# A change to a kernel

A Trainium2 kernel in raw Bass. Each change is traced through the code before it is run; then its result is given, and at the end why.

## The inputs

The reference program's inputs, by name, type and shape:

~~~text
x: float32 [128, 128, 2048]
itok_B_0_15: int32 [128]
itok_B_8_3872: int32 [128]
L0_cond_weights: float32 [16, 128, 128]
L1_cond_log_dt: float32 [128]
L1_cond_C: float32 [128, 64, 2]
L1_cond_log_A_real: float32 [128, 64]
L1_cond_A_imag: float32 [128, 64]
L1_cond_D: float32 [128]
~~~

## The kernel

This version passes the check below. Parts that the changes do not touch are left out, as marked.

~~~python
import concourse.bass as bass
from concourse import mybir
from contextlib import ExitStack
B, H, T = 128, 128, 2048
P = 128
N = 64
NCOND = 16
CHUNK = 256
NSEG = 2
SEG = T // NSEG
NCH = SEG // CHUNK
NBLK = SEG // P
BANK = 512
NQ = SEG // BANK
SLOTS = 4
GROUPS = H // SLOTS
AHEAD = 4
ROWS_FIRST = B + AHEAD
SETUP = 2, 4, 19, 20, 28, 29
ROW_GROUPS = (B - AHEAD) // SLOTS
PAD = 1024
PIECE = 256
COPIES = 16
KROW = P + CHUNK
ROUND = 12582912.0
LOG2E = 1.4426950408889634
LN2 = (0.693359375, -2.12194440e-4)
TWO_PI = (6.28125, 1.9350051879882812e-3, 3.019915981956752e-7)
INV_2PI = 0.15915494309189535
SIN_SCALE = 6.283185
EXP_POLY = [1 / 5040, 1 / 720, 1 / 120, 1 / 24, 1 / 6, 0.5, 1.0, 1.0]
HIGH, LOW = 17, 16
NEXP = HIGH + LOW
NTRIG = 2 * NEXP
COL_P1, COL_P2, COL_Q1, COL_Q2 = 0, HIGH, 2 * HIGH, 2 * HIGH + LOW
COL_M, COL_R, COL_DP = NTRIG, NTRIG + 2, NTRIG + 4
NCOL = NTRIG + 5
HS = 16
C_EYE, C_SWAP, C_ONES, C_TAU, C_OFF, C_EXP, C_DELTA = 0, 128, 256, 384, 384 + NTRIG, 384 + 2 * NTRIG, 384 + 2 * NTRIG + NEXP
NCONST = C_DELTA + CHUNK
def s4d_program(nc, x, cond, length, weights, log_dt, c_in, log_a_real, a_imag, d_in, const_in, out):
    fp32, fp32r, int32, uint8 = mybir.dt.float32, mybir.dt.float32r, mybir.dt.int32, mybir.dt.uint8
    ALU = mybir.AluOpType
    ACT = mybir.ActivationFunctionType
    x1_dram = [nc.dram_tensor(f"x1_scratch{i}", (B, H * SEG + PAD), fp32, kind="Internal").ap() for i in range(NSEG)]
    k_dram = nc.dram_tensor("k_scratch", (H, COPIES, 3 * KROW), fp32, kind="Internal").ap()
    b_dram = nc.dram_tensor("b_scratch", (H, P, 4 * P), fp32, kind="Internal").ap()
    edge_dram = nc.dram_tensor("edge_scratch", (H, P, B), fp32, kind="Internal").ap()
    ctx = ExitStack()
    with ctx:
        def sb(name, shape, dt=fp32):
            return ctx.enter_context(nc.sbuf_tensor(name, shape, dt))
        def sem(name):
            return ctx.enter_context(nc.semaphore(name))
        views = ExitStack()
        tile_r = [views.enter_context(nc.sbuf_tensor(f"tile_r{i}", [P, SEG], fp32r)) for i in range(SLOTS)]
# ... lines 57 to 60 left out
        row_x = [sb(f"row_x{i}", [P, SEG]) for i in range(SLOTS)]
# ... lines 62 to 99 left out
        def early(name, shape):
            return set_up.enter_context(nc.sbuf_tensor(name, shape, fp32))
# ... lines 102 to 116 left out
        x_hi = [sb(f"x_hi{i}", [P, SEG], fp32r) for i in range(2)]
        x_lo = [sb(f"x_lo{i}", [P, SEG], fp32r) for i in range(2)]
        w_hi = [sb(f"w_hi{i}", [P, P], fp32r) for i in range(2)]
        w_lo = [sb(f"w_lo{i}", [P, P], fp32r) for i in range(2)]
        bank = [ctx.enter_context(nc.psum_tensor(f"bank{i}", [P, BANK], fp32)) for i in range(8)]
# ... lines 122 to 132 left out
        row_halved = sem("row_halved")
        row_split = sem("row_split")
        row_made = sem("row_made")
# ... lines 136 to 170 left out
        u_ready = sem("u_ready")
        s_made = sem("s_made")
        s_ready = sem("s_ready")
        s_half = sem("s_half")
        s_split = sem("s_split")
        y_made = sem("y_made")
        y_seen = sem("y_seen")
        y_taken = sem("y_taken")
# ... lines 179 to 193 left out
        def row_groups(eng, group, *setup):
            group(0)
            for first, last, share in zip((1,) + SETUP, SETUP + (GROUPS,), setup + (None,)):
                with eng.Fori(first, last) as g:
                    group(g)
                if share:
                    share()
            for g in range(GROUPS, ROWS_FIRST // SLOTS):
                group(g)
        def channel_groups(eng, group):
            group(0, 0, True)
            with eng.Fori(1, ROW_GROUPS - 1) as g:
                group(g, 0, True)
            group(ROW_GROUPS - 1, 0, True)
            for g in range(ROW_GROUPS, GROUPS):
                group(g, 0, False)
            with eng.Fori(GROUPS, NSEG * GROUPS - 1) as g:
                group(g, 1, False)
            group(NSEG * GROUPS - 1, 1, False)
        def later(g, j, seg, d):
            k, gd = g * SLOTS + (j + d), g + (j + d) // SLOTS
            if isinstance(g, int):
                if k >= NSEG * H:
                    return None
                seg = k // H
            return seg, k, gd
        def states_before(seg, k):
            return k * NCH if seg == 0 else k * (NCH - 1) + H
        def splits_before(seg, k):
            return k * (NCH - 1) if seg == 0 else k * NCH - H
        def mats_before(seg, k):
            return k * 2 if seg == 0 else k + H
        def e_before(seg, k):
            return k * 3
        block = ctx.enter_context(nc.Block())
        NSETUP = 7
        @block.sync
        def _(sp):
# ... lines 232 to 239 left out
            sp.dma_start(d_bc[:, :], d_in.rearrange("(a h) -> a h", a=1).to_broadcast([P, H])).then_inc(consts_in, 16)
            def load_row(n, j, seg, b):
                if not (isinstance(n, int) and n < SLOTS):
                    sp.wait_ge(row_made, n * NQ - (SLOTS - 1) * NQ)
                sp.dma_start(row_x[j][:, :], x[bass.ds(b, 1), :, seg * SEG:(seg + 1) * SEG].rearrange("a c t -> (a c) t")).then_inc(x_loaded[j], 16)
            def rows(g, seg):
                for j in range(SLOTS):
                    n = g * SLOTS + j
                    load_row(n, j, seg, n if seg == 0 else n - B)
            def load_x1(seg, k, j, gd):
                if isinstance(k, int) and k % H == 0:
                    for i in range(SLOTS):
                        sp.wait_ge(x1_stored[i], 16 * (B // SLOTS) * (seg + 1))
                if not (isinstance(k, int) and k < SLOTS):
                    sp.wait_ge(x2_stored[j], gd * 16)
                sp.dma_start(tile[j], x1_dram[seg][:, bass.ds(k * SEG - seg * H * SEG, SEG)]).then_inc(x1_loaded[j], 16)
            def store_kernel(k, j):
                i = j % 2
                sp.wait_ge(k_ready, k + 1)
                sp.dma_start(k_dram[bass.ds(k, 1), :, :].rearrange("a s w -> (a s) w"), k_rows[i][:, :, :].rearrange("s n w -> s (n w)")).then_inc(k_stored[i], 16)
            def load_toeplitz(seg, k, j, gd):
                if seg == 0:
                    sp.wait_ge(k_stored[j % 2], gd * 32 + (j // 2 + 1) * 16)
                else:
                    sp.wait_ge(y_made, k * NQ - 3 * NQ)
                row = k_dram[bass.ds(k - seg * H, 1), 0:1, 0:1]
                for n, dst, first in ((1, t_hi[j][:, :].bitcast(fp32), 0), (2, t_lo[j][:, :].bitcast(fp32), 0), (0, toep[j][:, :], P)):
                    skewed = bass.AP(row.tensor, row.offset + (n * KROW + first), [[3 * KROW + P // COPIES, COPIES], [1, P // COPIES], [1, CHUNK - first]])
                    sp.dma_start(dst, skewed).then_inc(toep_loaded[j], 16)
            def store_x2(seg, k, j):
                sp.wait_ge(y_taken, k * NQ + NQ)
                sp.dma_start(out[:, bass.ds(k - seg * H, 1), seg * SEG:(seg + 1) * SEG].rearrange("b a t -> b (a t)"), tile[j]).then_inc(x2_stored[j], 16)
            def load_edge(k, j):
                i = j % 2
                if isinstance(k, int) and k < H + 2:
                    sp.wait_ge(edge_saved[i], 16 * (H // 2))
                else:
                    sp.wait_ge(y_made, k * NQ - NQ)
                sp.dma_start(edge[i][:, :], edge_dram[bass.ds(k - H, 1), :, :].rearrange("a n b -> (a n) b")).then_inc(edge_loaded[i], 16)
            def store_b(k, j):
                sp.wait_ge(b_ready, k + 1)
                sp.dma_start(b_dram[bass.ds(k, 1), :, :].rearrange("a s n -> (a s) n"), b_mat[j][:, :, :, :].bitcast(fp32).rearrange("s h a n -> s (h a n)")).then_inc(b_stored[j], 16)
            def load_b(k, j):
                if isinstance(k, int) and k < H + SLOTS:
                    sp.wait_ge(b_stored[j], 16 * GROUPS)
                sp.wait_ge(y_made, k * NQ - 3 * NQ)
                sp.dma_start(b_mat[j][:, :, :, :].bitcast(fp32).rearrange("s h a n -> s (h a n)"), b_dram[bass.ds(k - H, 1), :, :].rearrange("a s n -> (a s) n")).then_inc(b_loaded[j], 16)
            rows(0, 0)
            with sp.Fori(1, SETUP[-1] + 1) as g:
                rows(g, 0)
            sp.wait_ge(pads_zeroed, 2)
            for k in range(2):
                store_kernel(k, k)
                store_b(k, k)
            with sp.Fori(SETUP[-1] + 1, GROUPS) as g:
                rows(g, 0)
            for g in range(GROUPS, ROWS_FIRST // SLOTS):
                rows(g, 1)
            load_toeplitz(0, 0, 0, 0)
            sp.wait_ge(par_ready, 1)
            for k in range(3):
                load_x1(0, k, k, 0)
            for n in range(ROWS_FIRST, ROWS_FIRST + 3):
                load_row(n, n % SLOTS, 1, n - B)
            def channels(g, seg, with_rows):
                for j in range(SLOTS):
                    k = g * SLOTS + j
                    after, then, third = (later(g, j, seg, d) for d in (1, 2, 3))
                    j1, j2, j3 = ((j + d) % SLOTS for d in (1, 2, 3))
                    if after and after[0] == 0:
                        load_toeplitz(0, k + 1, j1, after[2])
                    if then and then[0] == 1:
                        load_toeplitz(1, k + 2, j2, then[2])
                    if third and third[0] == 1:
                        load_b(k + 3, j3)
                    if with_rows and not (isinstance(g, int) and k + 3 >= B - AHEAD):
                        load_row(k + ROWS_FIRST + 3, j3, 1, k + AHEAD + 3)
                    if after and after[0] == 0 and not (isinstance(k, int) and k == 0):
                        store_b(k + 1, j1)
                    if then and then[0] == 0:
                        store_kernel(k + 2, j2)
                    if third:
                        load_x1(third[0], third[1], j3, third[2])
                    if seg == 0:
                        sp.wait_ge(s_ready, states_before(0, k) + NCH)
                        sp.dma_start(edge_dram[bass.ds(k, 1), :, :].rearrange("a n b -> (a n) b"), edge[j % 2][:, :]).then_inc(edge_saved[j % 2], 16)
                    if then and then[0] == 1:
                        load_edge(k + 2, j2)
                    store_x2(seg, k, j)
            channel_groups(sp, channels)
            for j in range(SLOTS):
                sp.wait_ge(x2_stored[j], 16 * NSEG * GROUPS)
        @block.gpsimd
        def _(pool):
            done = [0]
            def link(ins):
                done[0] += 1
                ins.then_inc(pool_step, 1)
                pool.wait_ge(pool_step, done[0])
            for i in range(2):
                pool.memset(k_rows[i][:, :, CHUNK:KROW], 0.0).then_inc(pads_zeroed, 1)
# ... lines 341 to 344 left out
            def bc(ap, k):
                return ap.unsqueeze(2).to_broadcast([P, HS, k])
# ... lines 347 to 368 left out
            def make_e(seg, k, j):
                if not (isinstance(k, int) and k < SLOTS):
                    pool.wait_ge(y_made, k * NQ - 3 * NQ)
                    pool.wait_ge(e_ready, e_before(seg, k))
                if seg == 0:
# ... lines 374 to 391 left out
            def split_row(m, j):
                i = j % 2
                pool.wait_ge(row_halved, m + 1)
                pool.tensor_tensor(w_lo[i][:, :], w_sel[j][:, :], w_hi[i][:, :].bitcast(fp32), ALU.subtract)
                for at in range(0, SEG, PIECE):
                    cols = slice(at, at + PIECE)
                    last = pool.tensor_tensor(x_lo[i][:, cols], row_x[j][:, cols], x_hi[i][:, cols].bitcast(fp32), ALU.subtract)
                last.then_inc(row_split, 1)
            for m in range(2):
                split_row(m, m)
            def channels(g, with_rows):
                for j in range(SLOTS):
                    make_e(0, g * SLOTS + j, j)
                    if with_rows or j < 2:
                        split_row(g * SLOTS + (j - 2), (j + 2) % SLOTS)
            with pool.Fori(1, ROW_GROUPS) as g:
# ... lines 408 to 414 left out
        def _(act):
            def base_sines():
                act.wait_ge(base_arg, 1)
                nc.scalar.activation(trig_out[:, :, :], trig_arg[:, :, :], ACT.Sin, scale=SIN_SCALE).then_inc(base_trig, 1)
            def pick_w(n, j):
                if isinstance(n, int) and n == 0:
                    act.wait_ge(w_ready, 1)
                if not (isinstance(n, int) and n < SLOTS):
                    act.wait_ge(row_made, n * NQ - (SLOTS - 1) * NQ)
                which = act.value_load(cond_sb[0:1, bass.ds(n, 1)], min_val=0, max_val=NCOND - 1)
                nc.scalar.activation(w_sel[j][:, :], w_all[:, bass.ds(which, 1), :].rearrange("c k d -> c (k d)"), ACT.Copy).then_inc(w_picked, 1)
            def halve_x(m, j, q):
                i, n, cols = j % 2, m + ROWS_FIRST, slice(q * BANK, (q + 1) * BANK)
                if q == 0:
                    act.wait_ge(x_loaded[j], n * 4 + (16 - j * 4))
                ins = nc.scalar.activation(x_hi[i][:, cols], row_x[j][:, cols], ACT.Copy)
                if q == NQ - 1:
                    ins.then_inc(row_halved, 1)
            def condition_of(m):
                return act.value_load(cond_sb[0:1, bass.ds(m + ROWS_FIRST, 1)], min_val=0, max_val=NCOND - 1)
            def halve_w(m, j, which):
                n = m + ROWS_FIRST
                act.wait_ge(row_made, n * NQ - NQ)
                w = w_all[:, bass.ds(which, 1), :].rearrange("c k d -> c (k d)")
                nc.scalar.activation(w_sel[j][:, :], w, ACT.Copy)
                nc.scalar.activation(w_hi[j % 2][:, :], w, ACT.Copy)
            def take_row(n, j, q, from_bank):
                if q == 0 and not (isinstance(n, int) and n < SLOTS):
                    act.wait_ge(x1_stored[j], n * 4 - j * 4)
                act.wait_ge(row_made, n * NQ + (q + 1))
                nc.scalar.activation(row_y[j][:, q * BANK:(q + 1) * BANK], from_bank[:, :], ACT.Copy).then_inc(row_taken, 1)
            def store_row(n, j, seg, b):
                act.wait_ge(row_taken, n * NQ + NQ)
                act.dma_start(x1_dram[seg][bass.ds(b, 1), 0:H * SEG].rearrange("a (h t) -> (a h) t", t=SEG), row_y[j][:, :]).then_inc(x1_stored[j], 16)
            def rows(g):
                for j in range(SLOTS):
                    n = g * SLOTS + j
                    for q in range(NQ):
                        take_row(n, j, q, bank[(j % 2) * NQ + q])
                        if q == 0:
                            pick_w(n + 2, (j + 2) % SLOTS)
                    if isinstance(g, int) and g >= GROUPS:
                        store_row(n, j, 1, n - B)
                    else:
                        store_row(n, j, 0, n)
            def keep_parameters():
                act.wait_ge(turned_done, 5)
                for n, dst in enumerate((ar_t[:, :], f_t[:, :], table[:, :, COL_M], table[:, :, COL_M + 1])):
                    last = nc.scalar.activation(dst, bank[4][:, n * P:(n + 1) * P], ACT.Copy)
                last.then_inc(turned_kept, 1)
                nc.scalar.activation(ck_all[:, :, 0], bank[5][:, 0:P], ACT.Copy).then_inc(turned_kept, 1)
            def make_sines(half):
                act.wait_ge(sin_arg, H // HS)
                part = table[:, half * (H // 2):(half + 1) * (H // 2), 0:NTRIG]
                nc.scalar.activation(part, part, ACT.Sin, scale=SIN_SCALE).then_inc(sin_done, 1)
            def keep_b(k, j):
                act.wait_ge(gen_made, k + 1)
                act.wait_ge(k_made, k + 1)
                if not (isinstance(k, int) and k < SLOTS):
                    act.wait_ge(b_stored[j], k * 4 - j * 4)
                nc.scalar.activation(b_hi[j], b_part, ACT.Copy).then_inc(b_half, 1)
            def halve_e(seg, k, j):
                act.wait_ge(e_ready, e_before(seg, k) + 3)
                nc.scalar.activation(e_hi[j][:, :], e_mat[j][:, :], ACT.Copy).then_inc(e_half, 1)
            def first_matrices(k):
                for e in ((0, 1), (2,))[k]:
                    halve_e(0, e, e)
                keep_b(k, k)
            act.wait_ge(consts_in, 16 * (NSETUP + 1))
            act.wait_ge(w_in, 32)
            nc.scalar.activation(eye_r[:, :], eye, ACT.Copy).then_inc(eye_made, 1)
            pick_w(0, 0)
            pick_w(1, 1)
            row_groups(act, rows, base_sines, keep_parameters, lambda: make_sines(0), lambda: make_sines(1), lambda: first_matrices(0), lambda: first_matrices(1))
            def keep_u(k, j, q):
                act.wait_ge(u_made, k * NQ + (q + 1))
                blocks = t_bank[q][:, :].rearrange("s (k b) -> s k b", b=B)
                nc.scalar.activation(u_odd[j % 2][:, 2 * q:2 * q + 2, :], blocks[:, 1::2, :], ACT.Copy)
                nc.scalar.activation(u_hi[j % 2][:, 4 * q:4 * q + 4, :], blocks, ACT.Copy).then_inc(u_half, 1)
            def keep_s(seg, k, j, c):
                made = states_before(seg, k) + c
                act.wait_ge(s_made, made)
                if c == NCH and not (isinstance(k, int) and k < 2):
                    act.wait_ge(edge_saved[j % 2], k * 8 - j % 2 * 8)
                dst = edge[j % 2] if c == NCH else state[c]
                nc.scalar.activation(dst[:, :], s_bank[j % 2][:, (c - 1) * P:c * P], ACT.Copy).then_inc(s_ready, 1)
                if c < NCH:
                    act.wait_ge(s_ready, made)
                    nc.scalar.activation(s_hi[c][:, :], state[c][:, :], ACT.Copy).then_inc(s_half, 1)
            def halve_edge(k, j, gd):
                act.wait_ge(edge_loaded[j % 2], gd * 32 + (j // 2 + 1) * 16 - 16 * H // 2)
                act.wait_ge(y_made, k * NQ)
                nc.scalar.activation(s_hi[0][:, :], edge[j % 2][:, :], ACT.Copy).then_inc(s_half, 1)
            for q in range(NQ):
                keep_u(0, 0, q)
            halve_w(0, 0, condition_of(0))
            for q in range(NQ):
                halve_x(0, 0, q)
            def channels(g, seg, with_rows):
                for j in range(SLOTS):
                    k = g * SLOTS + j
                    j1, j2 = (j + 1) % SLOTS, (j + 2) % SLOTS
                    after, then, third = (later(g, j, seg, d) for d in (1, 2, 3))
                    if seg == 1:
                        halve_edge(k, j, g)
                    next_row = with_rows and not (isinstance(g, int) and k + 1 >= B - AHEAD)
                    if next_row:
                        which = condition_of(k + 1)
                    keep_s(seg, k, j, 1)
                    if next_row:
                        halve_w(k + 1, j1, which)
                        halve_x(k + 1, j1, 0)
                    if after:
                        keep_u(k + 1, j1, 0)
                    keep_s(seg, k, j, 2)
                    if after:
                        keep_u(k + 1, j1, 1)
                    keep_s(seg, k, j, 3)
                    if with_rows:
                        take_row(k + ROWS_FIRST, j, 0, row_bank)
                    if next_row:
                        halve_x(k + 1, j1, 1)
                    if then and then[0] == 0:
                        keep_b(k + 2, j2)
                    if third:
                        halve_e(third[0], k + 3, (j + 3) % SLOTS)
                    if seg == 0:
                        keep_s(seg, k, j, NCH)
                    if with_rows:
                        take_row(k + ROWS_FIRST, j, 1, row_bank)
                        store_row(k + ROWS_FIRST, j, 1, k + AHEAD)
            channel_groups(act, channels)
        @block.vector
        def _(dve):
            done = [0]
            def link(ins):
                done[0] += 1
                ins.then_inc(dve_step, 1)
                dve.wait_ge(dve_step, done[0])
            v = nc.vector
# ... lines 555 to 586 left out
            def complex_mult(o_re, o_im, a_re, a_im, b_re, b_im, conj=False):
                link(v.tensor_tensor(w0, a_re, b_re, ALU.mult))
                link(v.tensor_tensor(w1, a_im, b_im, ALU.mult))
                link(v.tensor_tensor(o_re, w0, w1, ALU.add if conj else ALU.subtract))
                link(v.tensor_tensor(w0, a_im, b_re, ALU.mult))
                link(v.tensor_tensor(w1, a_re, b_im, ALU.mult))
                link(v.tensor_tensor(o_im, w0, w1, ALU.subtract if conj else ALU.add))
# ... lines 594 to 618 left out
            dve.sem_inc(decay_done, 1)
            def mats(seg, k, j):
                i, p = j % 2, par[j]
                dve.wait_ge(par_ready, k + 1)
                if seg == 0 and not (isinstance(k, int) and k < 2):
                    dve.wait_ge(gen_made, k - 1)
                if not (isinstance(k, int) and k < 4):
                    dve.wait_ge(y_made, k * NQ - 3 * NQ)
                def pairs(dst, col):
                    return v.tensor_tensor(dst[:, :].rearrange("p (a n) -> p a n", a=2), halves[:, :].unsqueeze(1).to_broadcast([P, 2, N]),
                                           p[:, col:col + 2].unsqueeze(2).to_broadcast([P, 2, N]), ALU.mult)
                pairs(r_mat[j], COL_R).then_inc(mats_ready, 1)
                if seg == 0:
                    pairs(m_mat[i], COL_M).then_inc(mats_ready, 1)
            def keep_k(k, j):
                i = j % 2
                dve.wait_ge(gen_made, k + 1)
                if not (isinstance(k, int) and k < 2):
                    dve.wait_ge(k_stored[i], k * 8 - i * 8)
                v.scalar_tensor_tensor(k_rows[i][:, 0, 0:CHUNK], delta[0:COPIES, CHUNK - 1::-1], par[j][0:COPIES, COL_DP:COL_DP + 1],
                                       k_part[0:COPIES, :], ALU.mult, ALU.add).then_inc(k_made, 1)
            def halve_k(k, j):
                row = k_rows[j % 2]
                dve.wait_ge(k_made, k + 1)
                v.tensor_copy(row[:, 1, 0:CHUNK].bitcast(fp32r), row[:, 0, 0:CHUNK]).then_inc(k_half, 1)
            def split_k(k, j):
                row = k_rows[j % 2]
                dve.wait_ge(k_half, k + 1)
                v.tensor_tensor(row[:, 2, 0:CHUNK].bitcast(fp32r), row[:, 0, 0:CHUNK], row[:, 1, 0:CHUNK], ALU.subtract).then_inc(k_ready, 1)
            def split_b(k, j):
                dve.wait_ge(b_half, k + 1)
                v.tensor_tensor(b_lo[j], b_part, b_hi[j].bitcast(fp32), ALU.subtract).then_inc(b_ready, 1)
            def split_e(k, j):
                dve.wait_ge(e_half, k + 1)
                v.tensor_tensor(e_lo[j][:, :], e_mat[j][:, :], e_hi[j][:, :].bitcast(fp32), ALU.subtract).then_inc(e_split, 1)
            def split_u(k, j, q):
                dve.wait_ge(u_half, k * NQ + (q + 1))
                blocks = slice(4 * q, 4 * q + 4)
                v.tensor_tensor(u_lo[j % 2][:, blocks, :], t_bank[q][:, :].rearrange("s (k b) -> s k b", b=B),
                                u_hi[j % 2][:, blocks, :].bitcast(fp32), ALU.subtract).then_inc(u_ready, 1)
            def split_s(seg, k, j, c):
                dve.wait_ge(s_half, splits_before(seg, k) + (c + seg))
                whole = edge[j % 2] if c == 0 else state[c]
                v.tensor_tensor(s_lo[c][:, :], whole[:, :], s_hi[c][:, :].bitcast(fp32), ALU.subtract).then_inc(s_split, 1)
            def take_y(seg, k, j, q):
                dve.wait_ge(y_made, k * NQ + (q + 1))
                dve.sem_inc(y_seen, 1)
                cols = slice(q * BANK, (q + 1) * BANK)
                v.copy_predicated(tile[j][:, cols], mask[:, seg * SEG + q * BANK:seg * SEG + (q + 1) * BANK], y_bank[q][:, :]).then_inc(y_taken, 1)
            dve.wait_ge(pads_zeroed, 2)
            for k in range(2):
                mats(0, k, k)
                split_e(k, k)
            for k in range(2):
                keep_k(k, k)
                halve_k(k, k)
                split_k(k, k)
                split_b(k, k)
                if k == 0:
                    mats(0, 2, 2)
                    split_e(2, 2)
            for q in range(NQ):
                split_u(0, 0, q)
            def channels(g, seg, with_rows):
                for j in range(SLOTS):
                    k = g * SLOTS + j
                    j1, j2 = (j + 1) % SLOTS, (j + 2) % SLOTS
                    after, then = later(g, j, seg, 1), later(g, j, seg, 2)
                    if seg == 1:
                        split_s(seg, k, j, 0)
                    split_s(seg, k, j, 1)
                    third = later(g, j, seg, 3)
                    if third:
                        mats(third[0], k + 3, (j + 3) % SLOTS)
                    if then and then[0] == 0:
                        keep_k(k + 2, j2)
                    if after:
                        split_u(k + 1, j1, 0)
                    split_s(seg, k, j, 2)
                    if then and then[0] == 0:
                        halve_k(k + 2, j2)
                    if after:
                        split_u(k + 1, j1, 1)
                    if then and then[0] == 0:
                        split_k(k + 2, j2)
                    split_s(seg, k, j, 3)
                    take_y(seg, k, j, 0)
                    if then and then[0] == 0:
                        split_b(k + 2, j2)
                    if third:
                        split_e(k + 3, (j + 3) % SLOTS)
                    take_y(seg, k, j, 1)
            channel_groups(dve, channels)
        @block.tensor
        def _(pe):
            mm = nc.tensor.matmul
            pe.wait_ge(w_in, 32)
            def turn_parameters():
                pe.wait_ge(base_done, 1)
                for n in range(5):
                    nc.tensor.transpose(bank[4 + n // 4][:, (n % 4) * P:(n % 4 + 1) * P], turned[:, n, :], eye).then_inc(turned_done, 1)
            def row_product(n, j, q, to_bank):
                if q == 0:
                    pe.wait_ge(x_loaded[j], n * 4 + (16 - j * 4))
                    pe.wait_ge(w_picked, n + 1)
                if not (isinstance(n, int) and n < 2):
                    pe.wait_ge(row_taken, n * NQ + (q + 1 - 2 * NQ))
                mm(to_bank[:, :], w_sel[j][:, :], row_x[j][:, q * BANK:(q + 1) * BANK], start=True, stop=True).then_inc(row_made, 1)
            def rows(g):
                for j in range(SLOTS):
                    for q in range(NQ):
                        row_product(g * SLOTS + j, j, q, bank[(j % 2) * NQ + q])
            def turn(k, j, q):
                if not (isinstance(k, int) and k == 0):
                    pe.wait_ge(u_ready, k * NQ + (q - 1))
                for n in range(4):
                    at = (4 * q + n) * P
                    ins = nc.tensor.transpose(t_bank[q][:, n * P:(n + 1) * P].bitcast(fp32r), tile_r[j][:, at:at + P], eye_r[:, :])
                ins.then_inc(u_made, 1)
            def make_mats(k, j):
                i = j % 2
                pe.wait_ge(e_ready, e_before(0, k) + 3)
                pe.wait_ge(mats_ready, mats_before(0, k) + 2)
                pe.wait_ge(e_split, k + 1)
                if not (isinstance(k, int) and k == 0):
                    pe.wait_ge(b_ready, k)
                split_mm(k_part, ck[i][:, 0:1].to_broadcast([P, P]), ck[i][:, 1:2].to_broadcast([P, P]), e_hi[j][:, :], e_lo[j][:, :], start=True, stop=True)
                for p in range(2):
                    ins = mm(b_part[:, p, :], e_mat[j][:, p * P:(p + 1) * P], m_mat[i][:, :], start=True, stop=True)
                ins.then_inc(gen_made, 1)
            def split_mm(to, w_hi, w_lo, m_hi, m_lo, start, stop):
                mm(to, w_hi, m_hi, start=start, stop=False, skip_group_check=True)
                mm(to, w_hi, m_lo, start=False, stop=False, skip_group_check=True)
                return mm(to, w_lo, m_hi, start=False, stop=stop, skip_group_check=True)
            def row_in_parts(m, j, q):
                i, cols = j % 2, slice(q * BANK, (q + 1) * BANK)
                if q == 0:
                    pe.wait_ge(row_split, m + 1)
                pe.wait_ge(row_taken, m * NQ + (ROWS_FIRST * NQ + q))
                split_mm(row_bank[:, :], w_hi[i][:, :], w_lo[i][:, :], x_hi[i][:, cols], x_lo[i][:, cols], start=True, stop=True).then_inc(row_made, 1)
            def drive(seg, k, j):
                i, n = j % 2, NCH - seg
                if seg == 0:
                    pe.wait_ge(b_ready, k + 1)
                else:
                    pe.wait_ge(b_loaded[j], k * 4 + (16 - j * 4 - 4 * H))
                pe.wait_ge(u_ready, k * NQ + NQ)
                if not (isinstance(k, int) and k < 2):
                    pe.wait_ge(s_ready, states_before(seg, k - 1))
                u = [a[i][:, :, :].rearrange("s (c p) b -> s c p b", p=2)[:, 0:n, :, :] for a in (u_hi, u_lo)]
                for p in range(2):
                    ins = split_mm(s_bank[i][:, 0:n * P], b_hi[j][:, p, :], b_lo[j][:, p, :], u[0][:, :, p, :], u[1][:, :, p, :],
                                   start=(p == 0), stop=(p == 1))
                if seg == 0:
                    ins.then_inc(s_made, 1)
            def advance(seg, k, j, c):
                if c == 0:
                    pe.wait_ge(edge_loaded[j % 2], k * 8 + (16 - j % 2 * 8 - 8 * H))
                    whole = edge[j % 2]
                else:
                    pe.wait_ge(s_ready, states_before(seg, k) + c)
                    whole = state[c]
                mm(s_bank[j % 2][:, c * P:(c + 1) * P], r_mat[j][:, :], whole[:, :], start=False, stop=True, skip_group_check=True).then_inc(s_made, 1)
            def chunk_columns(c):
                return y_bank[c // 2][:, (c % 2) * CHUNK:(c % 2 + 1) * CHUNK]
            def from_chunk(k, j, c):
                i, y = j % 2, chunk_columns(c)
                split_mm(y, u_hi[i][:, 2 * c, :], u_lo[i][:, 2 * c, :], t_hi[j][:, CHUNK - 1::-1], t_lo[j][:, CHUNK - 1::-1], start=(c % 2 == 0), stop=False)
                mm(y[:, P:CHUNK], u_odd[i][:, c, :], toep[j][:, P - 1::-1], start=False, stop=True, skip_group_check=True)
            def from_state(seg, k, j, c):
                pe.wait_ge(s_split, splits_before(seg, k) + (c + seg))
                ins = split_mm(chunk_columns(c), s_hi[c][:, :], s_lo[c][:, :], e_hi[j][:, CHUNK - 1::-1], e_lo[j][:, CHUNK - 1::-1], start=False, stop=True)
                if c % 2:
                    ins.then_inc(y_made, 1)
            def channels(g, seg, with_rows):
                for j in range(SLOTS):
                    k = g * SLOTS + j
                    j1, j2 = (j + 1) % SLOTS, (j + 2) % SLOTS
                    after, then = later(g, j, seg, 1), later(g, j, seg, 2)
                    drive(seg, k, j)
                    if seg == 1:
                        pe.wait_ge(mats_ready, mats_before(1, k) + 1)
                    pe.wait_ge(toep_loaded[j], k * 12 + (48 - j * 12))
                    pe.wait_ge(e_split, k + 1)
                    for c in range(NCH):
                        if c >= 1 - seg and c < NCH - seg:
                            advance(seg, k, j, c)
                        if c % 2 == 0 and not (isinstance(k, int) and k == 0):
                            pe.wait_ge(y_taken, k * NQ + (c // 2 - 1))
                        from_chunk(k, j, c)
                        if c - 1 >= 1 - seg:
                            from_state(seg, k, j, c - 1)
                        if c == 0 and then and then[0] == 0:
                            make_mats(k + 2, j2)
                        if c == 0 and after:
                            pe.wait_ge(x1_loaded[j1], after[2] * 16 + 16)
                            for q in range(NQ):
                                turn(k + 1, j1, q)
                        if with_rows and c % 2:
                            row_in_parts(k, j, c // 2)
                    from_state(seg, k, j, NCH - 1)
            row_groups(pe, rows, None, turn_parameters, None, None, lambda: make_mats(0, 0), lambda: make_mats(1, 1))
            pe.wait_ge(turned_kept, 2)
            pe.wait_ge(row_taken, ROWS_FIRST * NQ)
            pe.wait_ge(x1_loaded[0], 16)
            pe.wait_ge(eye_made, 1)
            for q in range(NQ):
                turn(0, 0, q)
            channel_groups(pe, channels)
_INS = ["x", "itok_B_0_15", "itok_B_8_3872", "L0_cond_weights", "L1_cond_log_dt", "L1_cond_C",
        "L1_cond_log_A_real", "L1_cond_A_imag", "L1_cond_D"]
def _constants(np):
    c = np.zeros((P, NCONST), np.float32)
    rows = np.arange(P)
    c[rows, C_EYE + rows] = 1.0
# ... lines 834 to 843 left out
def kernel(**inputs):
# ... lines 845 to 849 left out
    for name, a in [(n, np.ascontiguousarray(inputs[n])) for n in _INS] + [("constants", _constants(np))]:
        arrays[f"in_{name}"] = a
        args.append(nc.dram_tensor(f"in_{name}", a.shape, mybir.dt.from_np(a.dtype), kind="ExternalInput").ap())
    out = nc.dram_tensor("out_0", (B, H, T), mybir.dt.float32, kind="ExternalOutput").ap()
# ... lines 854 to 857 left out
~~~

## The check

Each version is built for the chip and then run in the instruction-level simulator with its race detector on. The run must end, and the outputs must be finite and agree with the reference within bounds. A version can fail by a data race, a semaphore race, a deadlock, NaN or inf, wrong values, a read of memory that it has not written, or a refusal by the build. The simulator fills memory that was never written with NaN and refuses most reads of bytes that still belong to an earlier tile. The race detector takes semaphore waits and drains, with what follows from them, as order. Queue order serves between TensorE's matmuls and transposes, except in the row-tile case below; on another engine it does not order a compute instruction's write after an earlier compute instruction's read, whatever the distance. It also counts as data races, when nothing orders them, two engines on one PSUM bank and 32-partition quadrant, reads included; two matmuls from different row tiles of one tiling mode into one bank and quadrant; and two Pool instructions in which different Q7 cores both read or both write the same 16 partitions, the cores being counted from each operand's start partition. A wait on an engine's compute instruction covers its earlier compute instructions. Most reads of SBUF or PSUM bytes last written under another tensor's name are refused, padding included.

## Change 1, to the kernel above

~~~diff
--- before.py
+++ after.py
@@ -274,7 +274,8 @@
                 if isinstance(k, int) and k < H + 2:
                     sp.wait_ge(edge_saved[i], 16 * (H // 2))
                 else:
-                    sp.wait_ge(y_made, k * NQ - NQ)
+                    sp.wait_ge(s_split, k * NCH - (2 * NCH + H - 1))
+                    sp.wait_ge(s_made, k * (NCH - 1) + (H + 1 - 2 * (NCH - 1)))
                 sp.dma_start(edge[i][:, :], edge_dram[bass.ds(k - H, 1), :, :].rearrange("a n b -> (a n) b")).then_inc(edge_loaded[i], 16)
             def store_b(k, j):
                 sp.wait_ge(b_ready, k + 1)
@@ -295,9 +296,13 @@
                 rows(g, 0)
             for g in range(GROUPS, ROWS_FIRST // SLOTS):
                 rows(g, 1)
-            load_toeplitz(0, 0, 0, 0)
+            for k in range(2):
+                load_toeplitz(0, k, k, 0)
             sp.wait_ge(par_ready, 1)
-            for k in range(3):
+            load_x1(0, 0, 0, 0)
+            store_kernel(2, 2)
+            store_b(2, 2)
+            for k in range(1, 3):
                 load_x1(0, k, k, 0)
             for n in range(ROWS_FIRST, ROWS_FIRST + 3):
                 load_row(n, n % SLOTS, 1, n - B)
@@ -306,25 +311,25 @@
                     k = g * SLOTS + j
                     after, then, third = (later(g, j, seg, d) for d in (1, 2, 3))
                     j1, j2, j3 = ((j + d) % SLOTS for d in (1, 2, 3))
-                    if after and after[0] == 0:
-                        load_toeplitz(0, k + 1, j1, after[2])
-                    if then and then[0] == 1:
-                        load_toeplitz(1, k + 2, j2, then[2])
+                    if with_rows and not (isinstance(g, int) and k + 3 >= B - AHEAD):
+                        load_row(k + ROWS_FIRST + 3, j3, 1, k + AHEAD + 3)
+                    if then and then[0] == 0 and not (isinstance(k, int) and k == 0):
+                        store_b(k + 2, j2)
+                    if then:
+                        load_toeplitz(then[0], k + 2, j2, then[2])
+                    if then and then[0] == 1 and not (isinstance(k, int) and k < H):
+                        load_edge(k + 2, j2)
                     if third and third[0] == 1:
                         load_b(k + 3, j3)
-                    if with_rows and not (isinstance(g, int) and k + 3 >= B - AHEAD):
-                        load_row(k + ROWS_FIRST + 3, j3, 1, k + AHEAD + 3)
-                    if after and after[0] == 0 and not (isinstance(k, int) and k == 0):
-                        store_b(k + 1, j1)
-                    if then and then[0] == 0:
-                        store_kernel(k + 2, j2)
                     if third:
-                        load_x1(third[0], third[1], j3, third[2])
+                        load_x1(third[0], k + 3, j3, third[2])
                     if seg == 0:
                         sp.wait_ge(s_ready, states_before(0, k) + NCH)
                         sp.dma_start(edge_dram[bass.ds(k, 1), :, :].rearrange("a n b -> (a n) b"), edge[j % 2][:, :]).then_inc(edge_saved[j % 2], 16)
-                    if then and then[0] == 1:
+                    if then and then[0] == 1 and isinstance(k, int) and k < H:
                         load_edge(k + 2, j2)
+                    if third and third[0] == 0:
+                        store_kernel(k + 3, j3)
                     store_x2(seg, k, j)
             channel_groups(sp, channels)
             for j in range(SLOTS):
@@ -426,18 +431,15 @@
             def halve_x(m, j, q):
                 i, n, cols = j % 2, m + ROWS_FIRST, slice(q * BANK, (q + 1) * BANK)
                 if q == 0:
+                    act.wait_ge(row_made, n * NQ - NQ)
                     act.wait_ge(x_loaded[j], n * 4 + (16 - j * 4))
-                ins = nc.scalar.activation(x_hi[i][:, cols], row_x[j][:, cols], ACT.Copy)
-                if q == NQ - 1:
-                    ins.then_inc(row_halved, 1)
+                nc.scalar.activation(x_hi[i][:, cols], row_x[j][:, cols], ACT.Copy)
             def condition_of(m):
                 return act.value_load(cond_sb[0:1, bass.ds(m + ROWS_FIRST, 1)], min_val=0, max_val=NCOND - 1)
             def halve_w(m, j, which):
-                n = m + ROWS_FIRST
-                act.wait_ge(row_made, n * NQ - NQ)
                 w = w_all[:, bass.ds(which, 1), :].rearrange("c k d -> c (k d)")
                 nc.scalar.activation(w_sel[j][:, :], w, ACT.Copy)
-                nc.scalar.activation(w_hi[j % 2][:, :], w, ACT.Copy)
+                nc.scalar.activation(w_hi[j % 2][:, :], w, ACT.Copy).then_inc(row_halved, 1)
             def take_row(n, j, q, from_bank):
                 if q == 0 and not (isinstance(n, int) and n < SLOTS):
                     act.wait_ge(x1_stored[j], n * 4 - j * 4)
@@ -505,39 +507,38 @@
                 act.wait_ge(edge_loaded[j % 2], gd * 32 + (j // 2 + 1) * 16 - 16 * H // 2)
                 act.wait_ge(y_made, k * NQ)
                 nc.scalar.activation(s_hi[0][:, :], edge[j % 2][:, :], ACT.Copy).then_inc(s_half, 1)
+            keep_b(2, 2)
             for q in range(NQ):
                 keep_u(0, 0, q)
-            halve_w(0, 0, condition_of(0))
             for q in range(NQ):
                 halve_x(0, 0, q)
+            halve_w(0, 0, condition_of(0))
             def channels(g, seg, with_rows):
                 for j in range(SLOTS):
                     k = g * SLOTS + j
-                    j1, j2 = (j + 1) % SLOTS, (j + 2) % SLOTS
-                    after, then, third = (later(g, j, seg, d) for d in (1, 2, 3))
+                    j1, j3 = (j + 1) % SLOTS, (j + 3) % SLOTS
+                    after, third = later(g, j, seg, 1), later(g, j, seg, 3)
+                    next_row = with_rows and not (isinstance(g, int) and k + 1 >= B - AHEAD)
+                    if next_row:
+                        for q in range(NQ):
+                            halve_x(k + 1, j1, q)
+                        which = condition_of(k + 1)
                     if seg == 1:
                         halve_edge(k, j, g)
-                    next_row = with_rows and not (isinstance(g, int) and k + 1 >= B - AHEAD)
-                    if next_row:
-                        which = condition_of(k + 1)
                     keep_s(seg, k, j, 1)
                     if next_row:
                         halve_w(k + 1, j1, which)
-                        halve_x(k + 1, j1, 0)
-                    if after:
-                        keep_u(k + 1, j1, 0)
                     keep_s(seg, k, j, 2)
-                    if after:
-                        keep_u(k + 1, j1, 1)
+                    if third:
+                        halve_e(third[0], k + 3, j3)
+                    for q in range(NQ):
+                        if after:
+                            keep_u(k + 1, j1, q)
                     keep_s(seg, k, j, 3)
                     if with_rows:
                         take_row(k + ROWS_FIRST, j, 0, row_bank)
-                    if next_row:
-                        halve_x(k + 1, j1, 1)
-                    if then and then[0] == 0:
-                        keep_b(k + 2, j2)
-                    if third:
-                        halve_e(third[0], k + 3, (j + 3) % SLOTS)
+                    if third and third[0] == 0:
+                        keep_b(k + 3, j3)
                     if seg == 0:
                         keep_s(seg, k, j, NCH)
                     if with_rows:
@@ -669,7 +670,7 @@
             for k in range(2):
                 mats(0, k, k)
                 split_e(k, k)
-            for k in range(2):
+            for k in range(3):
                 keep_k(k, k)
                 halve_k(k, k)
                 split_k(k, k)
@@ -682,31 +683,28 @@
             def channels(g, seg, with_rows):
                 for j in range(SLOTS):
                     k = g * SLOTS + j
-                    j1, j2 = (j + 1) % SLOTS, (j + 2) % SLOTS
-                    after, then = later(g, j, seg, 1), later(g, j, seg, 2)
+                    j1, j3 = (j + 1) % SLOTS, (j + 3) % SLOTS
+                    after, third = later(g, j, seg, 1), later(g, j, seg, 3)
+                    makes = third and third[0] == 0
                     if seg == 1:
                         split_s(seg, k, j, 0)
                     split_s(seg, k, j, 1)
-                    third = later(g, j, seg, 3)
                     if third:
-                        mats(third[0], k + 3, (j + 3) % SLOTS)
-                    if then and then[0] == 0:
-                        keep_k(k + 2, j2)
-                    if after:
-                        split_u(k + 1, j1, 0)
+                        mats(third[0], k + 3, j3)
                     split_s(seg, k, j, 2)
-                    if then and then[0] == 0:
-                        halve_k(k + 2, j2)
-                    if after:
-                        split_u(k + 1, j1, 1)
-                    if then and then[0] == 0:
-                        split_k(k + 2, j2)
+                    if third:
+                        split_e(k + 3, j3)
+                    for q in range(NQ):
+                        if after:
+                            split_u(k + 1, j1, q)
                     split_s(seg, k, j, 3)
+                    if makes:
+                        keep_k(k + 3, j3)
                     take_y(seg, k, j, 0)
-                    if then and then[0] == 0:
-                        split_b(k + 2, j2)
-                    if third:
-                        split_e(k + 3, (j + 3) % SLOTS)
+                    if makes:
+                        halve_k(k + 3, j3)
+                        split_b(k + 3, j3)
+                        split_k(k + 3, j3)
                     take_y(seg, k, j, 1)
             channel_groups(dve, channels)
         @block.tensor
@@ -793,8 +791,8 @@
             def channels(g, seg, with_rows):
                 for j in range(SLOTS):
                     k = g * SLOTS + j
-                    j1, j2 = (j + 1) % SLOTS, (j + 2) % SLOTS
-                    after, then = later(g, j, seg, 1), later(g, j, seg, 2)
+                    j1, j3 = (j + 1) % SLOTS, (j + 3) % SLOTS
+                    after, third = later(g, j, seg, 1), later(g, j, seg, 3)
                     drive(seg, k, j)
                     if seg == 1:
                         pe.wait_ge(mats_ready, mats_before(1, k) + 1)
@@ -806,10 +804,10 @@
                         if c % 2 == 0 and not (isinstance(k, int) and k == 0):
                             pe.wait_ge(y_taken, k * NQ + (c // 2 - 1))
                         from_chunk(k, j, c)
+                        if c == 2 and third and third[0] == 0:
+                            make_mats(k + 3, j3)
                         if c - 1 >= 1 - seg:
                             from_state(seg, k, j, c - 1)
-                        if c == 0 and then and then[0] == 0:
-                            make_mats(k + 2, j2)
                         if c == 0 and after:
                             pe.wait_ge(x1_loaded[j1], after[2] * 16 + 16)
                             for q in range(NQ):
@@ -818,6 +816,7 @@
                             row_in_parts(k, j, c // 2)
                     from_state(seg, k, j, NCH - 1)
             row_groups(pe, rows, None, turn_parameters, None, None, lambda: make_mats(0, 0), lambda: make_mats(1, 1))
+            make_mats(2, 2)
             pe.wait_ge(turned_kept, 2)
             pe.wait_ge(row_taken, ROWS_FIRST * NQ)
             pe.wait_ge(x1_loaded[0], 16)
~~~

### Trace

1. Hunks in order.
- `load_edge`: for late k, the wait on `y_made` becomes waits on `s_split` and `s_made`.
- SP set-up: Toeplitz loads for channels 0 and 1; `store_kernel(2, 2)` and `store_b(2, 2)` after the first `load_x1`.
- SP `channels`: Toeplitz and b store now for k+2, kernel store for k+3, edge load earlier in segment 1, row load first.
- ACT `halve_x`/`halve_w`: the `row_made` wait and the `row_halved` increment trade places.
- ACT set-up and loop: `keep_b` for k+3, `halve_e` earlier, both x halves first.
- DVE set-up and loop: `keep_k`, `halve_k`, `split_b`, `split_k` for k+3.
- PE: `make_mats(k+3)` at c == 2, `make_mats(2, 2)` after the row groups.

2. Does `load_edge` wait for all readers of `edge[i]`? Channel k-2 used the slot. Its readers are `halve_edge` (ACT), `split_s(…, 0)` (DVE) and `advance(…, 0)` (PE). At k=130, `s_split` must reach 520-135 = 385; segment 0 makes 128*3 = 384, so 385 is channel 128's c=0 split. That split waits on `s_half`, so it follows ACT. `s_made` must reach 390+123 = 513; segment 0 makes 512, so 513 is channel 128's `advance` c=0. At k=255 the counts are 885 and 888; channel 253 starts after 1012-128 = 884 splits and 759+128 = 887 states. All three readers are covered.

3. Do those waits make a cycle on SP? In iteration k of segment 1, `load_edge(k+2)` needs channel k's first split and advance. These need `edge` k (issued in iteration k-2), b k (k-3) and `mats` k (DVE, k-3). `halve_edge` needs channel k-1's y, already forced by SP's `store_x2(k-1)`. No need points forward. For int k=126 and 127 the load stays after the edge save and waits for 1024 on `edge_saved`; the save of that same iteration is the 64th of its slot.

4. Set-up order. PE runs `make_mats(2, 2)` after the rows, needing `e_ready` 9, `mats_ready` 6, `e_split` 3, `b_ready` 2. DVE issues `mats(0, 2, 2)` and `split_e(2, 2)` inside k == 0; ACT's `first_matrices(1)` halves e 2. `b_ready` 2 is `split_b(1)`. DVE's `keep_k(2, 2)` waits `gen_made` 3 and `k_stored[0]` 16, the store of kernel 0 that SP issued before its later row loop. ACT's `keep_b(2, 2)` follows its row groups and needs `gen_made` 3 and `k_made` 3. SP's `store_kernel(2, 2)` needs `k_ready` 3; by then it has loaded every row PE needs and has issued `load_x1(0, 0, 0, 0)`. The chain PE, DVE, ACT, DVE, SP ends.

5. Is the generation PSUM area reused too soon? Its readers are `keep_k` (DVE), then `keep_b` after `k_made`, then `split_b` after `b_half`. `make_mats(k)` waits `b_ready` k, so `split_b(k-1)` is over; DVE's `keep_k(k-1)` precedes it. DVE and ACT are serialized, as the Trainium skill's PSUM page requires for one bank and quadrant. The bank assignment is in left-out lines; the printed widths (two y, two t, two s, row, and 256+256 for k and b) fill eight banks.

6. Steady state, k=5. PE: `drive(5)`, chunk 0, turn 6, advance 1, chunk 1, from_state 0 absent, row part 0, advance 2, chunk 2, `make_mats(8)`. The last needs e 8: Pool waits `y_made` 10, channels 0..4 done. It needs `mats(8)`, after DVE `split_s` 1, and `split_e(8)`, after `split_s` 2 and ACT `halve_e(8)`. State 2 comes from advance 1, already issued. ACT reaches `halve_e` after `keep_s` 2, so it needs nothing later on PE. `keep_u(6)` needs turn 6, issued at c == 0.

7. Then DVE `split_s` 3 needs `keep_s` 3, from advance 2, which precedes `make_mats(8)`. `keep_k(8)` gets `gen_made` 9; ACT's `keep_b(8)` gets both counts after `take_row` 0, whose row part was issued at c == 1. DVE's `take_y` 0 needs from_state 1, issued just after `make_mats`. `split_b(8)` then finds `b_half`. PE's row part 1 needs `take_row` 0 only. No cycle shows. At k=0, Pool has only `split_row(1)` outstanding; make_e for 0..3 belongs to partly left-out lines, and its Fori begins at channel 4.

8. Does any two-deep buffer now hold three generations? `m_mat`: `mats(k+3)` waits `gen_made` k+2, hence `make_mats(k+1)`, the slot's last reader. `k_rows`: `keep_k(8)` waits `k_stored[0]` 64, kernels 0, 2, 4, 6. `b_mat`: slot of channel k+3 is that of k-1; `gen_made` k+4 follows `drive(k-1)` on PE, and `keep_b(8)` waits `b_stored[0]` 32, the stores of 0 and 4. `ck` is filled in left-out lines, while its PE reader only moved earlier.

9. Toeplitz loaded two ahead: in segment 0 `load_toeplitz(k+2)` waits only `k_stored`. Who protects slot `t_hi[j2]`, read by channel k-2? SP has passed `store_x2(k-1)`, which waits `y_taken` for k-1; `take_y` waits `y_made`, so PE's reads in k-2 have ended. Counts: k=0 asks `k_stored[0]` 32, the stores of 0 and 2; set-up asks 16 of each. At k=126 the segment-1 branch asks `y_made` 250, channel 124 finished.

10. e buffers: earlier `halve_e(k+3)` writes channel k-1's slot. Its `e_ready` wait follows Pool's wait for `y_made` 2k, so PE's last `from_state(k-1)` is over. Closed.

11. Row halves. `halve_x` now waits `row_made` n*NQ-NQ, rows through n-2; the slot's last use was row n-2, and PE's row product itself waited `row_split`, so Pool is done too. `halve_w` follows on ACT with no wait of its own; `halve_x` carried it. `row_halved` on the last `w_hi` write covers the earlier `x_hi` writes. For m=1 `x_loaded[1]` must be 133*4+12 = 544, row 133's load from set-up.

12. `load_row` first in iteration k waits `row_made` 2(k+132), row part k-1 finished, slot j3's previous row. SP already saw channel k-1 end. Closed.

13. `load_b(131)` at symbolic k=128 has no `b_stored` wait; the slot's last DMA reader is `store_b(127)`, now issued in iteration 125 instead of 126. Later SP DMAs that were waited on (the edge saves) complete after it; the DMA page says that an earlier descriptor has then finished reading. The change only lengthens this gap.

14. Boundaries: b stores run 0,1,2 in set-up and 3..127 in loops (k=0 skipped, k=1 stores 3). Kernel stores are 0..2 then 3..127. `makes` turns off at k=125 in DVE, ACT and PE together. No name removed (`then`, `j2`) is still used in the rewritten loops.

15. Weighing: no step ended in a fault. The riskiest new access is the early refill of `edge[i]`, closed by the paired `s_split` and `s_made` waits; next is `t_hi[j2]`, closed by `store_x2(k-1)`. Left-out overlays of set-up tensors are the remaining doubt. The forecast is a pass.

Verdict before the run: it passes the check (chance of passing: 84 in 100).

### Result

The version passed the check. It also gave the right result on a Trainium2 chip.

## Why change 1 passed

A near version failed with a data race:

~~~text
RaceCondition: Single-core race (core 0)
READ(w_sel0) without proper synchronization with prior op WRITE(w_sel0) which is Activation instruction #552, but this READ is only synchronized with Activation instructions through #551.
Prior Instruction I-2940 : ACT Activation out=[dt.float32@w_sel0_set:[[128, 128], [1, 128]]] in=[dt.float32@w_all_set:R[Activation_tmp_2938][[2048, 128], [1, 128]], 0, 1, 0] func=ActivationFunctionType.Copy 
Current Instruction I-1260 :  PL TensorTensor wait:S[row_halved]>=1 out=[dt.float32r@w_lo0_set:[[128, 128], [1, 128]]] in=[dt.float32@w_sel0_set:[[128, 128], [1, 128]], dt.float32@w_hi0_set:[[128, 128], [1, 128]]] op=AluOpType.subtract 
~~~

From that version to this one:

~~~diff
--- before.py
+++ after.py
@@ -434,7 +434,5 @@
                     act.wait_ge(row_made, n * NQ - NQ)
                     act.wait_ge(x_loaded[j], n * 4 + (16 - j * 4))
-                ins = nc.scalar.activation(x_hi[i][:, cols], row_x[j][:, cols], ACT.Copy)
-                if q == NQ - 1:
-                    ins.then_inc(row_halved, 1)
+                nc.scalar.activation(x_hi[i][:, cols], row_x[j][:, cols], ACT.Copy)
             def condition_of(m):
                 return act.value_load(cond_sb[0:1, bass.ds(m + ROWS_FIRST, 1)], min_val=0, max_val=NCOND - 1)
@@ -442,5 +440,5 @@
                 w = w_all[:, bass.ds(which, 1), :].rearrange("c k d -> c (k d)")
                 nc.scalar.activation(w_sel[j][:, :], w, ACT.Copy)
-                nc.scalar.activation(w_hi[j % 2][:, :], w, ACT.Copy)
+                nc.scalar.activation(w_hi[j % 2][:, :], w, ACT.Copy).then_inc(row_halved, 1)
             def take_row(n, j, q, from_bank):
                 if q == 0 and not (isinstance(n, int) and n < SLOTS):
~~~

The easiest break is the handoff of the weight halves from ACT to Pool. The change issues `halve_x` before `halve_w`, so the last ACT write that Pool's `split_row` needs is now `w_hi`, no longer `x_hi`. `split_row` has one wait, `pool.wait_ge(row_halved, m + 1)`, and then reads `w_sel`, `w_hi`, `row_x` and `x_hi`. This version puts `.then_inc(row_halved, 1)` on the `w_hi` activation, the last of the group; by the check's rule, a wait on an engine's compute instruction covers its earlier compute instructions, so it covers `w_sel` and both pieces of `x_hi` too.

The near version left the increment on the last `x_hi` activation. Its message shows Pool's I-1260, waiting `S[row_halved]>=1`, reading `w_sel0` while synchronized with Activation instructions only through #551; the write of `w_sel0`, I-2940, is #552, the next one. The `w_hi` write comes after that, so it was uncovered as well, though the message names only `w_sel0`.

In the kernel before the change the same increment on `x_hi` was sound, because `halve_w` ran before `halve_x`.

The trace in hindsight. Step 11 decided it: "`row_halved` on the last `w_hi` write covers the earlier `x_hi` writes", which is the near version's fault turned round; it left `w_sel` unnamed, but that write is earlier on ACT too.

Step 9 holds: SP's iteration k-1 ended with `store_x2(k-1)`, so channel k-2's reads of `t_hi[j2]` are over.

Step 6 is right in "from_state 0 absent": with `seg` 0, c - 1 must be at least 1, so at c == 1 none is issued, which agrees. 

Steps 5 and 8 rested on left-out lines for the banks and `ck`. The pass settles, in the simulator, the doubt over set-up overlays.

To carry over. When a change reorders one engine's writes that share a single completion increment, check that the increment sits on the last write that the waiting engine reads.
